# A change to a kernel

A Trainium2 kernel in raw Bass. Each change is traced through the code before it is run; then its result is given, and at the end why.

## The inputs

The reference program's inputs, by name, type and shape:

~~~text
x: float32 [32, 32, 512]
ctx_768: float32 [32, 257, 384]
mask_BxS2_bk0: bool [32, 257]
L0_xattn_ln_x_g: float32 [384]
L0_xattn_ln_x_b: float32 [384]
L0_xattn_ln_l_g: float32 [512]
L0_xattn_ln_l_b: float32 [512]
L0_xattn_qn_g: float32 [64]
L0_xattn_kn_g: float32 [64]
L0_xattn_Wq: float32 [512, 512]
L0_xattn_Wkv: float32 [1024, 384]
L0_xattn_Wlkv: float32 [1024, 512]
L0_xattn_Wo: float32 [512, 512]
L0_xattn_bo: float32 [512]
L0_attn_W: float32 [1536, 512]
L0_attn_b: float32 [1536]
L0_ffn_router_w: float32 [8, 512]
L0_ffn_lora_down: float32 [8, 16, 512]
L0_ffn_lora_up: float32 [8, 512, 16]
L1_xattn_Wq: float32 [512, 512]
L1_xattn_bq: float32 [512]
L1_xattn_Wk: float32 [384, 512]
L1_xattn_bk: float32 [512]
L1_xattn_Wv: float32 [384, 512]
L1_xattn_bv: float32 [512]
L1_xattn_Wo: float32 [512, 512]
L1_xattn_bo: float32 [512]
L1_attn_Wq1: float32 [512, 512]
L1_attn_Wk1: float32 [512, 512]
L1_attn_Wq2: float32 [512, 512]
L1_attn_Wk2: float32 [512, 512]
L1_attn_Wv: float32 [512, 512]
L1_attn_Wout: float32 [512, 512]
L1_ffn_router_w: float32 [8, 512]
L1_ffn_wg: float32 [8, 1024, 512]
L1_ffn_wu: float32 [8, 1024, 512]
L1_ffn_wd: float32 [8, 512, 1024]
~~~

## The kernel

This version passes the check below. Parts that the changes do not touch are left out, as marked.

~~~python
from contextlib import ExitStack
import numpy as np
import concourse.bass as bass
from concourse import mybir
F32, F16, BF16 = mybir.dt.float32, mybir.dt.float16, mybir.dt.bfloat16
U8, I32 = mybir.dt.uint8, mybir.dt.int32
ALU = mybir.AluOpType
ACT = mybir.ActivationFunctionType
AX = mybir.AxisListType
ds = bass.ds
P = 128
B, S, D = 32, 32, 512
SC, DC = 257, 384
CK, XK = D // P, DC // P
TOK = B * S
NT = TOK // P
BPT = P // S
FULL = SC - 1
KEYS = FULL + S + 1
TAIL = 3 * (S + 1)
# ... lines 21 to 26 left out
WS = 16.0
MASKED = -1e30
WCOLS = [("q0", CK * D), ("lkv0", CK * 2 * D), ("kv0", XK * 2 * D), ("k1", XK * D), ("v1", XK * D),
# ... lines 30 to 39 left out
STAGE, STAGES = 1024, 4
VCOLS = [("lng", CK), ("lnb", CK), ("lxg", XK), ("lxb", XK), ("qg", 1), ("kg", 1), ("bqk0", 2 * CK),
         ("bq1", CK), ("bk1", CK), ("bv1", CK)]
VAT = {}
_at = 0
for _n, _c in VCOLS:
    VAT[_n] = _at
# ... lines 47 to 53 stand in the diff
        self.nc, self.made, self.starts, self.stage = nc, {}, starts, stage
    def begin(self, engine, *names):
        for name in names:
            engine.sem_inc(self[name], self.starts[name])
    def passed(self, engine, who):
        engine.sem_inc(self[f"{self.stage}_{who}_passed"], 1)
    def __getitem__(self, name):
# ... lines 61 to 63 left out
def product(pe, out, left, right, first=True, last=True, shared=False):
    lh, ll = left
    rh, rl = right
    pe.matmul(out, lh, rh, start=first, stop=False, skip_group_check=shared)
    pe.matmul(out, lh, rl, start=False, stop=False, skip_group_check=shared)
    return pe.matmul(out, ll, rh, start=False, stop=last, skip_group_check=shared)
class Norm:
    def __init__(self, sig, name, work):
        self.sig = sig
        self.stat, self.rstd, self.done = sig[name + "_stat"], sig[name + "_rstd"], sig[name + "_norm"]
        self.w = work
    def stats(self, dve, u, n, src, rows=P):
# ... lines 76 to 78 left out
        self.sig.passed(dve, "dve")
# ... lines 80 to 86 left out
    def scale(self, dve, u, n, src, y, rows=P):
        _, mv, rs = self.w[u]
        dve.wait_ge(self.rstd, n + 1)
        dve.tensor_scalar(y, src, mv[0:rows, 0:1], rs[0:rows, 0:1], ALU.subtract, ALU.mult).then_inc(self.done, 1)
def stage(st, program):
    nc = st["nc"]
    st["sig"] = Signals(nc, STARTS, program.__name__)
    program(st)
    nc.clear_and_free_semaphores(list(st["sig"].made.values()))
    nc.all_engine_barrier()
def perceiver(nc, d, out):
    ctx = ExitStack()
    with ctx:
        sb = lambda c, name, shape, dt=F32: c.enter_context(nc.sbuf_tensor(name, shape, dt))
        X = sb(ctx, "X", [P, NT, D])
        XT = sb(ctx, "XT", [P, 2, CK, TOK], F16)
# ... lines 103 to 105 left out
        LG = sb(ctx, "LG", [P, NT, E1])
        mhalf = sb(ctx, "mhalf", [P, 8])
        work = [[sb(ctx, f"st{u}", [P, 6]), sb(ctx, f"mv{u}", [P, 4]), sb(ctx, f"rs{u}", [P, 1])] for u in range(2)]
        st = dict(nc=nc, d=d, out=out, sb=sb, X=X, XT=XT, LG=LG, vecs=vecs, vecs16=vecs16, ident=ident,
# ... lines 110 to 118 left out
        with ExitStack() as c12:
            st["KL"] = sb(c12, "KL", [P, 2, CK, TOK], F16)
            st["KR"] = sb(c12, "KR", [P, 2, CK, B], F16)
            st["W12"] = sb(c12, "W12", [P, 2, XK * 2 * D], F16)
# ... lines 123 to 132 left out
def load_weights(st, c, block, tag, first, cols, dst, base=0):
    nc, sig, d = st["nc"], st["sig"], st["d"]
# ... lines 135 to 143 left out
    def scalar(act):
        for n, (a, w) in enumerate(pieces):
            act.wait_ge(came[n % STAGES], 16 * (n // STAGES + 1))
            act.activation(dst[:, 0, base + a:base + a + w], ring[n % STAGES][:, 0:w], ACT.Copy, scale=WS).then_inc(hi_done, 1)
    def vector(dve):
        for n, (a, w) in enumerate(pieces):
            dve.wait_ge(came[n % STAGES], 16 * (n // STAGES + 1))
            dve.wait_ge(hi_done, n + 1)
            dve.scalar_tensor_tensor(dst[:, 1, base + a:base + a + w], ring[n % STAGES][:, 0:w], WS,
                                     dst[:, 0, base + a:base + a + w], ALU.mult, ALU.subtract).then_inc(lo_done, 1)
    return sync, scalar, vector, (lo_done, len(pieces))
def latents(st):
    nc, d, sig, sb = st["nc"], st["d"], st["sig"], st["sb"]
    X, XT, KL, KR, K1R = st["X"], st["XT"], st["KL"], st["KR"], st["K1R"]
    vecs, vecs16, ident, mhalf = st["vecs"], st["vecs16"], st["ident"], st["mhalf"]
    QP, LP, CP, RP = (0, 2), (2, 6), (6, 9), (9, 12)
    with ExitStack() as c:
        W = sb(c, "W1", [P, 2, CK * 3 * D], F16)
        W12 = st["W12"]
        W1R = sb(c, "W1R", [P, 2, 2 * XK * D], F16)
# ... lines 164 to 169 left out
        LT = [sb(c, f"LT{u}", [P, 2, CK, P], F16) for u in range(2)]
# ... lines 171 to 177 left out
        remT = sb(c, "remT", [P, XK, B])
        remTh = sb(c, "remTh", [P, 2, XK, B], F16)
        pT = [c.enter_context(nc.psum_tensor(f"pT{u}", [P, D], F32)) for u in range(2)]
        pQ, pK, pV = (c.enter_context(nc.psum_tensor(n, [P, D], F32)) for n in ("pQ", "pK", "pV"))
# ... lines 182 to 185 left out
        pair = lambda t, *ix: (t[(slice(None), 0, *ix)], t[(slice(None), 1, *ix)])
        def split_into(n):
            dst, first = (W, 0) if n < CP[0] else (W12, CP[0]) if n < RP[0] else (W1R, RP[0])
            at = slice((n - first) * STAGE, (n - first + 1) * STAGE)
            return dst[:, 0, at], dst[:, 1, at]
# ... lines 191 to 263 left out
        def _(dve):
            def low(n):
                hi, lo = split_into(n)
                dve.wait_ge(sig["w_hi"], n + 1)
                dve.scalar_tensor_tensor(lo, pieces[n][:, :], WS, hi, ALU.mult, ALU.subtract).then_inc(sig["w_lo"], 1)
# ... lines 269 to 278 left out
            def turned_low(t, parts, cols):
                dve.wait_ge(sig["lat_hi"], t + 1)
                dve.tensor_tensor(LT[t % 2][:, 1, 0:parts, 0:cols],
                                  z[t % 2][:, 0:parts * cols].rearrange("p (k n) -> p k n", k=parts),
                                  LT[t % 2][:, 0, 0:parts, 0:cols], ALU.subtract).then_inc(sig["lat_lo"], 1)
# ... lines 284 to 299 left out
            def head_low(t, i, dst, g):
                dve.wait_ge(sig[f"hT{i}_hi"], t + 1)
                dve.scalar_tensor_tensor(dst[:, 1, :, t * P:(t + 1) * P], pH[i][:, :].rearrange("p (k n) -> p k n", k=CK),
                                         vecs[:, VAT[g]:VAT[g] + 1], dst[:, 0, :, t * P:(t + 1) * P],
                                         ALU.mult, ALU.subtract).then_inc(sig[f"hT{i}_lo"], 1)
# ... lines 305 to 320 left out
            dve.tensor_scalar(mask16[:, 0:FULL], mask8[:, 0:FULL], 1.0, -MASKED, ALU.subtract, ALU.mult).then_inc(sig["mask_row"], 1)
# ... lines 322 to 353 left out
            dve.tensor_tensor(remTh[:, 1, :, :], remT[:, :, :], remTh[:, 0, :, :], ALU.subtract).then_inc(sig["rem_lo"], 1)
# ... lines 355 to 357 left out
            for k in range(CK):
                dve.wait_ge(sig["k1r_hi"], CK)
                dve.scalar_tensor_tensor(K1R[:, 1, k, :], pT[1][:, k * B:(k + 1) * B],
                                         vecs16[:, VAT["bk1"] + k:VAT["bk1"] + k + 1], K1R[:, 0, k, :],
                                         ALU.add, ALU.subtract).then_inc(sig["k1r_lo"], 1)
# ... lines 363 to 376 left out
        def _(act):
            def high(n):
                hi, _ = split_into(n)
                act.wait_ge(sig[f"w_in{n}"], 16)
                act.activation(hi, pieces[n][:, :], ACT.Copy, scale=WS).then_inc(sig["w_hi"], 1)
            def turned(t, parts, cols, g, b):
                act.wait_ge(sig["latT"], t + 1)
                for k in range(parts):
                    at = slice(k * cols, (k + 1) * cols)
                    act.activation(z[t % 2][:, at], pT[t % 2][:, at], ACT.Identity, bias=vecs[:, VAT[b] + k:VAT[b] + k + 1],
                                   scale=vecs[:, VAT[g] + k:VAT[g] + k + 1]).then_inc(sig["lat_z"], 1)
# ... lines 388 to 394 left out
            def value_high(t):
# ... lines 396 to 398 left out
                act.activation(vl[t % 2][:, 0, :], pV[:, :], ACT.Copy, scale=1.0 / WS).then_inc(sig["vl_hi"], 1)
            def head_high(t, i, dst, g):
                act.wait_ge(sig[f"hT{i}"], t + 1)
                act.activation(dst[:, 0, :, t * P:(t + 1) * P], pH[i][:, :].rearrange("p (k n) -> p k n", k=CK),
                               ACT.Copy, scale=vecs[:, VAT[g]:VAT[g] + 1]).then_inc(sig[f"hT{i}_hi"], 1)
# ... lines 404 to 425 left out
            act.activation(remTh[:, 0, :, :], remT[:, :, :], ACT.Copy).then_inc(sig["rem_hi"], 1)
# ... lines 427 to 434 left out
            act.activation(v1[:, 0, :], pQ[0:B, :], ACT.Copy, scale=1.0 / WS).then_inc(sig["v1_hi"], 1)
# ... lines 436 to 439 left out
            act.activation(vl[0][0:B, 0, :], pV[0:B, :], ACT.Copy, scale=1.0 / WS).then_inc(sig["vl_hi"], 1)
            act.wait_ge(sig["hT1"], NT + 1)
            act.activation(KR[:, 0, :, :], pH[1][:, 0:CK * B].rearrange("p (k n) -> p k n", k=CK), ACT.Copy,
                           scale=vecs[:, VAT["kg"]:VAT["kg"] + 1]).then_inc(sig["hT1_hi"], 1)
# ... lines 444 to 517 left out
def cross0(st):
    nc, d, sig, sb = st["nc"], st["d"], st["sig"], st["sb"]
    XT, KL, KR, vecs, ident, mhalf = st["XT"], st["KL"], st["KR"], st["vecs"], st["ident"], st["mhalf"]
    W = st["W12"][:, :, :].rearrange("p a (k n) -> p a k n", k=XK)
    SCALE = HD0 ** -0.5
    with ExitStack() as c:
# ... lines 524 to 527 left out
        LT = [sb(c, f"cLT{u}", [P, 2, XK, FULL], F16) for u in range(2)]
        sq, ss, rn, kh = sb(c, "csq", [P, D]), sb(c, "css", [P, H0]), sb(c, "crn", [P, H0]), sb(c, "ckh", [P, D])
        khat = [sb(c, f"khat{u}", [P, 2, CK, KEYS], F16) for u in range(2)]
        vb = [sb(c, f"vb{u}", [P, 2, 2, D], F16) for u in range(2)]
# ... lines 532 to 539 left out
        ps = lambda n, s: c.enter_context(nc.psum_tensor(n, s, F32))
        pT, pK, pV, pKT, pP, pO = (ps(n, [P, D]) for n in ("cpT", "cpK", "cpV", "cpKT", "cpP", "cpO"))
# ... lines 542 to 545 left out
        def walk(eng, body, before, after):
            before()
            body(0, 0, 0, True, True)
            body(1, 1, 1, True, True)
            with eng.Fori(0, (B - 4) // 2) as i:
                body(i * 2 + 2, 0, 2, True, True)
                body(i * 2 + 3, 1, 2, True, True)
            body(B - 2, 0, 2, True, False)
            body(B - 1, 1, 2, False, False)
            after()
# ... lines 556 to 585 left out
        def _(pool):
# ... lines 587 to 590 left out
            def low(b, u):
                pool.wait_ge(sig["c0_zhi"], b + 1)
                pool.tensor_tensor(LT[u][:, 1, :, :], z[:, :, :], LT[u][:, 0, :, :], ALU.subtract).then_inc(sig["c0_zlo"], 1)
# ... lines 594 to 610 left out
            def body(b, u, prev, nxt, nxt2):
# ... lines 612 to 621 left out
        def _(dve):
# ... lines 623 to 675 left out
            def out_low(b):
                dve.wait_ge(sig["c0_ohi"], 2 * b + 2)
                o = pO[:, 256:512].rearrange("p (k n) -> p k n", k=CK)
                for j in range(2):
                    rows = slice(j * HD0, (j + 1) * HD0)
                    dve.tensor_tensor(XT[rows, 1, :, ds(b * S, S)], o[rows, :, j * S:(j + 1) * S],
                                      XT[rows, 0, :, ds(b * S, S)], ALU.subtract).then_inc(sig["c0_olo"], 1)
# ... lines 683 to 693 left out
            def body(b, u, prev, nxt, nxt2):
# ... lines 695 to 733 left out
        def _(act):
            sig.begin(act, "c0_exp", "c0_z")
            def affine(b):
                act.wait_ge(sig["c0_zlo"], b + STARTS["c0_zlo"])
                for k in range(XK):
# ... lines 739 to 741 left out
                    act.activation(z[:, k, :], src, ACT.Identity, bias=vecs[:, VAT["lxb"] + k:VAT["lxb"] + k + 1],
                                   scale=vecs[:, VAT["lxg"] + k:VAT["lxg"] + k + 1]).then_inc(sig["c0_z"], 1)
# ... lines 744 to 772 left out
            def gather(b, u, full):
                if full:
                    act.wait_ge(sig["c0_s"], b - 1)
                    sig.passed(act, "act")
                for j in range(2):
                    for k in range(2):
                        at = (2 * k + j) * S
                        act.activation(qbd[u][j * HD0:(j + 1) * HD0, :, k::2, at:at + S],
                                       XT[j * HD0:(j + 1) * HD0, :, k::2, ds(b * S, S)], ACT.Copy).then_inc(sig["c0_side"], 1)
            def body(b, u, prev, nxt, nxt2):
# ... lines 783 to 814 left out
        def _(pe):
            sig.begin(pe, "c0_kt", "c0_pt")
            hl = lambda t, *ix: (t[(slice(None), 0, *ix)], t[(slice(None), 1, *ix)])
            def turn_context(b, u, prev):
                if prev == 2:
                    pe.wait_ge(sig["c0_ptlo"], 2 * b - 4)
                for i in range(2):
# ... lines 822 to 824 left out
                    for k in range(XK):
                        dst = pT[:, k * FULL + i * P:k * FULL + (i + 1) * P] if k < 2 else pP[:, i * P:(i + 1) * P]
# ... lines 827 to 860 left out
            def outputs(b, u):
                pe.wait_ge(sig["c0_ptlo"], 2 * b + 2)
                pe.wait_ge(sig["c0_vlo"], 2 * b + 2 + STARTS["c0_vlo"])
                pe.wait_ge(sig[f"v3_in{u}"], 16 * b + (32 - 16 * u))
                parts = [(k, k // 2, slice((2 * k) % 4 * S, ((2 * k) % 4 + 2) * S), slice(k * P, (k + 1) * P)) for k in range(CK)]
                o = lambda k: pO[:, 256 + k * 64:256 + (k + 1) * 64]
                for k, g, qs, fs in parts:
                    for i in range(2):
                        product(pe, o(k), (vb[u][:, i, 0, fs], vb[u][:, i, 1, fs]),
                                (PT[:, 0, g, i, qs], PT[:, 1, g, i, qs]), k == 0 and i == 0, False, True)
                for k, g, qs, fs in parts:
                    m = pe.matmul(o(k), v3[u][:, fs], PTt[:, g, qs], start=False, stop=k == CK - 1, skip_group_check=True)
                m.then_inc(sig["c0_o"], 1)
            def before():
                turn_context(0, 0, 0)
            def body(b, u, prev, nxt, nxt2):
                pe.wait_ge(sig["c0_zlo"], b + 1 + STARTS["c0_zlo"])
# ... lines 878 to 900 left out
def gates(sig, dve, name, n, lg, tri, w):
# ... lines 902 to 917 left out
    dve.tensor_tensor(sh, lg, mx.unsqueeze(2).broadcast_to([P, m, 8]), ALU.subtract).then_inc(sig[name + "_sh"], 1)
# ... lines 919 to 940 left out
class Turn:
    def __init__(self, sig, name, ready, y, bank, LT, ident):
        self.sig, self.n, self.ready, self.y, self.bank, self.LT, self.ident = sig, name, ready, y, bank, LT, ident
# ... lines 944 to 950 left out
    def parts(self, t, u):
        dst = self.LT(t, u) if callable(self.LT) else self.LT[u][:, :, :, :]
        return self.bank[u][:, :].rearrange("p (k n) -> p k n", k=CK), dst[:, 0, :, :], dst[:, 1, :, :]
    def high(self, act):
        def f(t, u):
            src, hi, _ = self.parts(t, u)
            act.wait_ge(self.sig[self.n + "_T"], t + 1)
            act.activation(hi, src, ACT.Copy).then_inc(self.sig[self.n + "_hi"], 1)
        return f
    def low(self, dve):
        def f(t, u):
            src, hi, lo = self.parts(t, u)
            dve.wait_ge(self.sig[self.n + "_hi"], t + 1)
            dve.tensor_tensor(lo, src, hi, ALU.subtract).then_inc(self.sig[self.n + "_lo"], 1)
        return f
def middle(st):
    nc, d, sig, sb, kept = st["nc"], st["d"], st["sig"], st["sb"], st["kept"]
    X, XT, vecs16, ident, mhalf = st["X"], st["XT"], st["vecs16"], st["ident"], st["mhalf"]
    pieces, widths = st["W3in"], st["W3cols"]
    OP, QP, LP, NP = (0, 2), (2, 8), (8, 10), (10, len(widths))
    with ExitStack() as c:
        cols = WAT["q1"] + CK * D - WAT["o0"]
        W = sb(c, "W3", [P, 2, cols], F16)
# ... lines 974 to 991 left out
        hl = lambda t, *ix: (t[(slice(None), 0, *ix)], t[(slice(None), 1, *ix)])
# ... lines 993 to 1001 left out
        def _(pool):
# ... lines 1003 to 1008 left out
            pool.affine_select(out=sel[:, :].rearrange("p (b s) -> p b s", b=BPT), in_=sel[:, :].rearrange("p (b s) -> p b s", b=BPT),
                               compare_op=ALU.not_equal, fill=1.0, base=0,
                               pattern=[[-S, BPT], [0, S]], channel_multiplier=1).then_inc(sig["m_const"], 1)
# ... lines 1012 to 1032 left out
        def _(dve):
            def split(n):
                a = slice(at[n], at[n] + widths[n])
                dve.wait_ge(sig["m_whi"], n + 1)
                dve.scalar_tensor_tensor(W[:, 1, a], pieces[n][:, :], WS, W[:, 0, a], ALU.mult, ALU.subtract).then_inc(sig["m_wlo"], 1)
# ... lines 1038 to 1052 left out
            def turned_low(n, t, bank, LT):
                dve.wait_ge(sig[f"m_t{n}_hi"], t + 1)
                dve.tensor_tensor(LT[:, 1, :, :], quads(bank[:, :]), LT[:, 0, :, :], ALU.subtract).then_inc(sig[f"m_t{n}_lo"], 1)
            def head_low(t, dst, bank, first, name):
                dve.wait_ge(sig[name + "_hi"], CK * t + CK)
                for k in range(CK):
                    dve.scalar_tensor_tensor(dst[:, 1, k, :], bank[:, k * P:(k + 1) * P], first(k), dst[:, 0, k, :],
                                             ALU.add, ALU.subtract).then_inc(sig[name + "_lo"], 1)
# ... lines 1061 to 1063 left out
            def value_low(t):
                dve.wait_ge(sig["m_v_hi"], t + 1)
                dve.tensor_tensor(v[:, 1, :], zt[:, :], v[:, 0, :], ALU.subtract).then_inc(sig["m_v_lo"], 1)
            def soft(t):
# ... lines 1068 to 1071 left out
                dve.wait_ge(sig["m_sc"], BPT * t + BPT)
# ... lines 1073 to 1080 left out
            def soft_low(t):
                dve.wait_ge(sig["m_a_hi"], BPT * t + BPT)
                for g in range(BPT):
                    r = slice(g * S, (g + 1) * S)
                    dve.tensor_tensor(aB[r, 1, r], ex[r, :], aB[r, 0, r], ALU.subtract).then_inc(sig["m_a_lo"], 1)
# ... lines 1086 to 1103 left out
            def down_low(t):
                dve.wait_ge(sig["m_d_hi"], t + 1)
                dve.tensor_tensor(dT[:, 1, :], pDt, dT[:, 0, :], ALU.subtract).then_inc(sig["m_d_lo"], 1)
# ... lines 1107 to 1160 left out
        def _(act):
            def split(n):
                act.wait_ge(kept[f"w3_in{n}"], 16)
                act.activation(W[:, 0, at[n]:at[n] + widths[n]], pieces[n][:, :], ACT.Copy, scale=WS).then_inc(sig["m_whi"], 1)
            def scale(n, t, y, before):
# ... lines 1166 to 1169 left out
                act.activation(y[:, :], X[:, t, :], ACT.Identity, bias=rs_[:, 1:2], scale=rs_[:, 0:1]).then_inc(sig[f"m_{n}_y"], 1)
            def turned_high(n, t, bank, LT):
                act.wait_ge(sig[f"m_t{n}_T"], t + 1)
                act.activation(LT[:, 0, :, :], quads(bank[:, :]), ACT.Copy).then_inc(sig[f"m_t{n}_hi"], 1)
            def head_high(t, dst, bank, first, name):
                act.wait_ge(sig[name], t + 1)
                for k in range(CK):
                    act.activation(dst[:, 0, k, :], bank[:, k * P:(k + 1) * P], ACT.Identity, bias=first(k)).then_inc(sig[name + "_hi"], 1)
            def value_high(t):
                act.wait_ge(sig["m_vz"], t + 1)
                act.activation(v[:, 0, :], zt[:, :], ACT.Copy).then_inc(sig["m_v_hi"], 1)
            def soft_exp(t):
                act.wait_ge(sig["m_mx"], 2 * t + 2)
                act.activation(ex[:, :], sc[:, :], ACT.Exp, bias=mx[:, 1:2], scale=1.0 / (WS * WS * D),
                               accum_out=rs[:, 0:1]).then_inc(sig["m_ex"], 1)
            def soft_high(t):
                act.wait_ge(sig["m_an"], t + 1)
                for g in range(BPT):
                    r = slice(g * S, (g + 1) * S)
                    act.activation(aB[r, 0, r], ex[r, :], ACT.Copy).then_inc(sig["m_a_hi"], 1)
# ... lines 1190 to 1192 left out
            def down_high(t):
                act.wait_ge(sig["m_dT"], t + 1)
                act.activation(dT[:, 0, :], pDt, ACT.Copy).then_inc(sig["m_d_hi"], 1)
# ... lines 1196 to 1198 left out
            for s in range(NT + 3):
# ... lines 1200 to 1209 left out
                if t is not None:
                    scale("a", t, ya, "m_ta_T")
# ... lines 1212 to 1219 left out
                if last is not None:
                    head_high(last, XT[:, :, :, last * P:(last + 1) * P], bO, lambda k: bias("bq1", k), "m_q1")
# ... lines 1222 to 1228 left out
                if b is not None:
                    if b:
                        act.wait_ge(sig["m_tb_T"], b)
                    scale("b", b, yb, "m_xf")
                if q is not None:
                    scale("q", q, yq, "m_tq_T")
# ... lines 1235 to 1237 left out
        def _(pe):
            def rows_times(dst, left, w, a, n=D):
                for k in range(CK):
                    i = product(pe, dst, left(k), (w[:, 0, k, a:a + n], w[:, 1, k, a:a + n]), k == 0, k == CK - 1)
                return i
            def columns_times(dst, w, a, LT, chunks):
                for m in chunks:
                    for k in range(CK):
                        r = slice(a + m * P, a + (m + 1) * P)
                        i = product(pe, dst[:, m * P:(m + 1) * P], (w[:, 0, k, r], w[:, 1, k, r]), hl(LT, k), k == 0, k == CK - 1)
# ... lines 1248 to 1257 left out
            for s in range(NT + 3):
                t, b, q, last = lanes(s)
                if t is not None:
                    wait_after("m_xg", t - 2)
                    rows_times(bO[:, :], lambda k: hl(XT, k, slice(t * P, (t + 1) * P)), Wo, 0).then_inc(sig["m_o"], 1)
                if q is not None:
                    pe.wait_ge(sig["m_tb_lo"], q + 1)
                    wait_after("m_dg", q)
                    rows_times(pDn, lambda k: hl(LTb, k), Wd, 0, P)
                    rows_times(pLg, lambda k: hl(LTb, k), Wr, 0, 8).then_inc(sig["m_lg"], 1)
                if b is not None:
                    pe.wait_ge(sig["m_q_lo"], CK * b + CK)
                    pe.wait_ge(sig["m_k_lo"], CK * b + CK)
                    wait_after("m_sc", BPT * b)
                    for k in range(CK):
                        i = product(pe, pScore, hl(kT, k), hl(qT, k), k == 0, k == CK - 1)
# ... lines 1274 to 1300 left out
                if b is not None:
                    pe.wait_ge(sig["m_a_lo"], BPT * b + BPT)
# ... lines 1303 to 1306 left out
                    product(pe, bA[:, :], hl(aB), hl(v)).then_inc(sig["m_ao"], 1)
                if q is not None:
# ... lines 1309 to 1313 left out
                    product(pe, bO[:, :], hl(dT), hl(Wu, 0)).then_inc(sig["m_up"], 1)
                if t is not None:
# ... lines 1316 to 1322 left out
                    rows_times(bV[:, :], lambda k: hl(LTa, k), Wqkv, 2 * D).then_inc(sig["m_v"], 1)
# ... lines 1324 to 1332 left out
def walk(eng, body, before=None, after=None):
    if before:
        before()
    body(0, 0, False, True)
    with eng.Fori(0, (B - 2) // 2) as i:
        body(i * 2 + 1, 1, True, True)
        body(i * 2 + 2, 0, True, True)
    body(B - 1, 1, True, False)
    if after:
        after()
def cross1(st):
    nc, d, sig, sb = st["nc"], st["d"], st["sig"], st["sb"]
    XT, K1R, vecs, vecs16, ident = st["XT"], st["K1R"], st["vecs"], st["vecs16"], st["ident"]
    SCALE = HD1 ** -0.5 / (WS * WS)
    G = CK
    with ExitStack() as c:
        W = sb(c, "W4", [P, 2, 2 * XK * D], F16)
        Wk = W[:, :, 0:XK * D].rearrange("p a (k n) -> p a k n", k=XK)
        Wv = W[:, :, XK * D:].rearrange("p a (k n) -> p a k n", k=XK)
        xT = [sb(c, f"dx{u}", [P, XK, FULL]) for u in range(2)]
        v3 = [sb(c, f"dv3_{u}", [3 * G, D], F16) for u in range(2)]
        LT = [sb(c, f"dLT{u}", [P, 2, XK, FULL], F16) for u in range(2)]
        khat = [sb(c, f"dk{u}", [P, 2, CK, SC], F16) for u in range(2)]
        vb = [sb(c, f"dvb{u}", [P, 2, 2, D], F16) for u in range(2)]
        qbd = [sb(c, f"dq{u}", [P, 2, CK, P], F16) for u in range(2)]
        pr = sb(c, "dpr", [P, G, SC])
        mx, nm, rsum, rinv = (sb(c, n, [P, G]) for n in ("dmx", "dnm", "drsum", "drinv"))
        PT = sb(c, "dPT", [P, 2, G, 2 * P], F16)
        PTt = sb(c, "dPTt", [3 * G, P], F16)
        third, thrice = sb(c, "dthird", [P, 1]), sb(c, "dthrice", [P, 3 * G])
        zo = sb(c, "dzo", [P, CK, S])
# ... lines 1364 to 1369 stand in the diff
        hl = lambda t, *ix: (t[(slice(None), 0, *ix)], t[(slice(None), 1, *ix)])
        @block.sync
        def _(sp):
            def context(b, u, wait):
                if wait:
                    sp.wait_ge(sig["d_xlo"], b - 1)
                sp.dma_start(xT[u][:, :, :], d["ctxT"][ds(b, 1), :, :, :].rearrange("a p k n -> p (a k) n"))\
                  .then_inc(sig[f"d_x{u}"], 16)
            def tail(b, u, wait):
                if wait:
                    sp.wait_ge(sig["d_o"], b - 1)
                for g in range(G):
                    fs = slice(g * P, (g + 1) * P)
                    sp.dma_start(v3[u][3 * g:3 * g + 3, fs], st["vrem1"][ds(b * 3, 3), fs]).then_inc(sig[f"d_v3_{u}"], 16)
# ... lines 1384 to 1399 left out
        def _(pool):
# ... lines 1401 to 1403 left out
                pool.memset(v3[u][:, :], 0.0).then_inc(sig["d_const"], 1)
            pool.wait_ge(sig["d_const"], 4)
            def low(b, u):
                pool.wait_ge(sig["d_xhi"], b + 1)
                pool.tensor_tensor(LT[u][:, 1, :, :], xT[u][:, :, :], LT[u][:, 0, :, :], ALU.subtract).then_inc(sig["d_xlo"], 1)
            def gather_key(b, u):
# ... lines 1410 to 1420 stand in the diff
            load[2](dve)
            dve.wait_ge(sig["d_const"], 2)
            def high(b, u):
                dve.wait_ge(sig[f"d_x{u}"], 8 * b + (16 - 8 * u))
                if not isinstance(b, int) or b >= 2:
                    dve.wait_ge(sig["d_v"], 2 * b - 2)
                dve.tensor_copy(LT[u][:, 0, :, :], xT[u][:, :, :]).then_inc(sig["d_xhi"], 1)
            def key_low(b, u, half):
                for m in (2 * half, 2 * half + 1):
                    if m % 2 == 0:
                        dve.wait_ge(sig["d_khi"], CK * b + m + 2)
                    dve.scalar_tensor_tensor(khat[u][:, 1, m, 0:FULL], pK[m // 2][:, (m % 2) * FULL:(m % 2 + 1) * FULL],
                                             vecs16[:, VAT["bk1"] + m:VAT["bk1"] + m + 1], khat[u][:, 0, m, 0:FULL],
# ... lines 1434 to 1440 stand in the diff
                dve.tensor_reduce(mx[:, :], pS[:, :, 0:SC], AX.X, ALU.max).then_inc(sig["d_mx"], 1)
                dve.wait_ge(sig["d_mx"], b + 1)
                dve.tensor_scalar(nm[:, :], mx[:, :], -SCALE, None, ALU.mult).then_inc(sig["d_nm"], 1)
            def softmax_scale(b, half):
                dve.wait_ge(sig["d_exp"], G * b + 2 * half + 2 + STARTS["d_exp"])
                gs = slice(2 * half, 2 * half + 2)
# ... lines 1447 to 1453 left out
            def probs_low(b, half):
                gs = slice(2 * half, 2 * half + 2)
                dve.wait_ge(sig["d_pthi"], 3 * b + 1 + 2 * half)
                dve.tensor_tensor(PT[:, 1, gs, :], pS[:, gs, 0:2 * P], PT[:, 0, gs, :], ALU.subtract).then_inc(sig["d_ptlo"], 1)
                if half:
                    dve.scalar_tensor_tensor(PTt[:, :], PTt[:, :], third[0:3 * G, :], pS[0:3 * G, G - 1, 2 * P:3 * P], ALU.mult, ALU.add)\
# ... lines 1460 to 1474 stand in the diff
                if nxt:
                    high(b + 1, 1 - u)
                if prev:
                    softmax_scale(b - 1, 0)
                    softmax_scale(b - 1, 1)
                key_low(b, u, 0)
                key_low(b, u, 1)
                value_low(2 * b, u, 0)
                if prev:
                    probs_low(b - 1, 0)
                    probs_low(b - 1, 1)
# ... lines 1486 to 1492 stand in the diff
                    softmax_scale(B - 1, half)
# ... lines 1494 to 1500 stand in the diff
                dve.tensor_scalar(third[:, :], third[:, :], -1.0, None, ALU.mult).then_inc(sig["d_third"], 1)
                high(0, 0)
                dve.wait_ge(sig["d_third"], 2)
            walk(dve, body, before, after)
        @block.scalar
        def _(act):
            sig.begin(act, "d_exp")
            load[1](act)
            act.wait_ge(sig["d_const"], 4)
            def key_high(b, u):
                for m in range(CK):
                    if m % 2 == 0:
                        act.wait_ge(sig["d_k"], 2 * b + m // 2 + 1)
                    act.activation(khat[u][:, 0, m, 0:FULL], pK[m // 2][:, (m % 2) * FULL:(m % 2 + 1) * FULL], ACT.Identity,
# ... lines 1515 to 1521 stand in the diff
                    act.activation(qbd[u][r, :, :, r], XT[r, :, :, ds(b * S, S)], ACT.Copy).then_inc(sig["d_side"], 1)
            def exps(b):
                act.wait_ge(sig["d_nm"], b + 1)
                act.wait_ge(sig["d_pt"], 2 * b + STARTS["d_pt"])
                for g in range(G):
                    act.activation(pr[:, g, :], pS[:, g, 0:SC], ACT.Exp, bias=nm[:, g:g + 1], scale=SCALE,
                                   accum_out=rsum[:, g:g + 1]).then_inc(sig["d_exp"], 1)
            def probs_high(b, half):
                act.wait_ge(sig["d_pt"], 2 * b + half + 1 + STARTS["d_pt"])
                gs = slice(2 * half, 2 * half + 2)
                act.activation(PT[:, 0, gs, :], pS[:, gs, 0:2 * P], ACT.Copy).then_inc(sig["d_pthi"], 1)
                if half:
                    act.activation(PTt[:, :], pS[0:3 * G, G - 1, 2 * P:3 * P], ACT.Copy).then_inc(sig["d_pthi"], 1)
            def out_high(b):
                act.wait_ge(sig["d_z"], BPT * b + BPT + STARTS["d_z"])
                sig.passed(act, "act")
                act.activation(XT[:, 0, :, ds(b * S, S)], zo[:, :, :], ACT.Copy).then_inc(sig["d_ohi"], 1)
            def body(b, u, prev, nxt):
                if prev:
                    exps(b - 1)
                key_high(b, u)
# ... lines 1543 to 1552 stand in the diff
            def after():
                exps(B - 1)
                probs_high(B - 1, 0)
                probs_high(B - 1, 1)
                out_high(B - 1)
            walk(act, body, None, after)
        @block.tensor
        def _(pe):
            sig.begin(pe, "d_pt")
            pe.wait_ge(*load[3])
            def keys(b, u):
                pe.wait_ge(sig["d_xlo"], b + 1)
                for m in range(CK):
                    if m % 2 == 0:
                        pe.wait_ge(sig["d_klo"], (CK * b - CK + m + 2 if not isinstance(b, int) or b else 0) + STARTS["d_klo"])
                    for k in range(XK):
                        i = product(pe, pK[m // 2][:, (m % 2) * FULL:(m % 2 + 1) * FULL], hl(Wk, k, slice(m * P, (m + 1) * P)),
# ... lines 1570 to 1579 stand in the diff
                pe.wait_ge(sig["d_side"], BPT * (b + 1))
                pe.wait_ge(sig["d_kr"], b + 1)
                if not isinstance(b, int) or b:
                    pe.wait_ge(sig["d_ptlo"], 3 * b)
                for g in range(G):
                    i = product(pe, pS[:, g, 0:SC], hl(qbd[u], g), hl(khat[u], g))
                i.then_inc(sig["d_s"], 1)
            def turn_probs(b):
                for half in range(2):
                    pe.wait_ge(sig["d_pr"], (G + 1) * b + 3 * half + 2)
                    for g in (2 * half, 2 * half + 1):
                        for i in range(2):
                            t = pe.transpose(pS[:, g, i * P:(i + 1) * P], pr[:, g, i * P:(i + 1) * P], ident[:, :])
# ... lines 1593 to 1601 stand in the diff
                        pe.wait_ge(sig["d_ptlo"], 3 * b + 1 + g)
                    fs = slice(g * P, (g + 1) * P)
                    for i in range(2):
                        cs = slice(i * P, (i + 1) * P)
                        product(pe, pO[:, g, :], (vb[u][:, i, 0, fs], vb[u][:, i, 1, fs]), hl(PT, g, cs), g == 0 and i == 0, False, True)
                for g in range(G):
                    fs = slice(g * P, (g + 1) * P)
                    m = pe.matmul(pO[:, g, :], v3[u][:, fs], PTt[:, :], start=False, stop=g == G - 1, skip_group_check=True)
                m.then_inc(sig["d_o"], 1)
            def body(b, u, prev, nxt):
# ... lines 1612 to 1627 stand in the diff
    X, XT, XR, ident, mhalf, LG = st["X"], st["XT"], st["XR"], st["ident"], st["mhalf"], st["LG"]
    MATS = 4
    with ExitStack() as c:
        cols = WAT["r1"] + CK * E1 - WAT["o1"]
        W = sb(c, "W5", [P, 2, cols], F16)
        w5 = lambda n, m: W[:, :, WAT[n] - WAT["o1"]:WAT[n] - WAT["o1"] + CK * m].rearrange("p a (k n) -> p a k n", k=CK)
        Wo, Wv, Wout, Wr = w5("o1", D), w5("pv", D), w5("out1", D), w5("r1", E1)
# ... lines 1635 to 1637 left out
        y, LT = two("y", [P, D]), two("LT", [P, 2, CK, P], F16)
# ... lines 1639 to 1641 left out
        t1, pf = two("t1", [P, BPT, P]), two("pf", [P, BPT, P])
# ... lines 1643 to 1650 left out
        ta = Turn(sig, "p_ta", na.done, y, bT, LT, ident)
        te = Turn(sig, "p_te", ne.done, y, bT, lambda t, u: XT[:, :, :, ds(t * P, P)], ident)
        hl = lambda t, *ix: (t[(slice(None), 0, *ix)], t[(slice(None), 1, *ix)])
        tile = lambda t: X[:, ds(t, 1), :].rearrange("p a n -> p (a n)")
# ... lines 1655 to 1662 left out
        def _(pool):
# ... lines 1664 to 1668 left out
            m4 = mask[:, :].rearrange("p (b s) -> p b s", b=BPT)
            pool.affine_select(out=m4, in_=m4, compare_op=ALU.is_ge, fill=0.0, base=0,
                               pattern=[[-S, BPT], [0, S]], channel_multiplier=1).then_inc(sig["p_const"], 1)
# ... lines 1672 to 1678 left out
            def pattern_low(g):
                def f(t, u):
                    pool.wait_ge(sig[f"p_pathi{g}"], t + 1)
                    ps = pat[u][:, :, g * BPT:(g + 1) * BPT, :]
                    pool.tensor_tensor(ps[:, 1, :, :], pf[u][:, :, :], ps[:, 0, :, :], ALU.subtract).then_inc(sig[f"p_patlo{g}"], 1)
                return f
            def rows_low(t, u):
                pool.wait_ge(sig["p_xrhi"], t + 1)
                sig.passed(pool, "pool")
                dst = XR[:, ds(t, 1), :, :].rearrange("p a h n -> p (a h) n")
                pool.tensor_tensor(dst[:, 1, :], y[u][:, :], dst[:, 0, :], ALU.subtract).then_inc(sig["p_xrlo"], 1)
# ... lines 1690 to 1692 left out
        def _(dve):
# ... lines 1694 to 1696 left out
            def residual_o(t, u):
# ... lines 1698 to 1702 left out
                sig.passed(dve, "dve")
# ... lines 1704 to 1717 left out
            def mat_low(m):
                def f(t, u):
                    dve.wait_ge(sig[f"p_mhi{m}"], t + 1)
                    dve.tensor_tensor(mT[m][u][:, 1, :, :], bT[u].rearrange("p (k n) -> p k n", k=CK), mT[m][u][:, 0, :, :],
                                      ALU.subtract).then_inc(sig[f"p_mlo{m}"], 1)
                return f
            def value_low(t, u):
                dve.wait_ge(sig["p_vhi"], t + 1)
                dve.scalar_tensor_tensor(v[u][:, 1, :], bA[u], 1.0 / WS, v[u][:, 0, :], ALU.mult, ALU.subtract).then_inc(sig["p_vlo"], 1)
            def pattern(g):
                def f(t, u):
# ... lines 1729 to 1732 left out
                    dve.tensor_tensor(t1[u][:, :, :], banks[u][:, :, at:at + P],
                                      mask[:, :].unsqueeze(1).broadcast_to([P, BPT, P]), ALU.mult).then_inc(sig[f"p_t{g}"], 1)
# ... lines 1735 to 1738 left out
            def out_low(t, u):
                dve.wait_ge(sig["p_yhi"], t + 1)
                dve.tensor_tensor(yT[u][:, 1, :, :], bA[u].rearrange("p (k n) -> p k n", k=CK), yT[u][:, 0, :, :],
                                  ALU.subtract).then_inc(sig["p_ylo"], 1)
            def residual_p(t, u):
# ... lines 1744 to 1746 left out
                sig.passed(dve, "dve")
                ne.stats(dve, u, t, tile(t))
            def logits(t, u):
                dve.wait_ge(sig["p_xrlo"], t + 1)
                dve.wait_ge(sig["p_lg"], t + 1)
                dve.tensor_scalar(LG[:, ds(t, 1), :].rearrange("p a e -> p (a e)"), bC[u][:, 0:E1], 1.0 / WS, None, ALU.mult)\
                   .then_inc(sig["p_lgc"], 1)
            by_pairs(dve, [residual_o, lambda t, u: na.scale(dve, u, t, tile(t), y[u][:, :]), ta.low(dve), rope(0), value_low,
                           rope(1), mat_low(0), rope(2), mat_low(1), rope(3), mat_low(2), mat_low(3)]
                     + [pattern(g) for g in range(CK)] + [out_low, residual_p,
                        lambda t, u: ne.scale(dve, u, t, tile(t), y[u][:, :]), te.low(dve), logits])
        @block.scalar
        def _(act):
            load[1](act)
            act.wait_ge(sig["p_const"], 3)
            def value_high(t, u):
                act.wait_ge(sig["p_v"], t + 1)
                act.activation(v[u][:, 0, :], bA[u], ACT.Copy, scale=1.0 / WS).then_inc(sig["p_vhi"], 1)
            def mat_high(m):
                def f(t, u):
                    act.wait_ge(sig[f"p_mT{m}"], t + 1)
                    act.activation(mT[m][u][:, 0, :, :], bT[u].rearrange("p (k n) -> p k n", k=CK), ACT.Copy).then_inc(sig[f"p_mhi{m}"], 1)
                return f
            def pattern_high(g):
                def f(t, u):
                    act.wait_ge(sig[f"p_pf{g}"], t + 1)
                    act.activation(pat[u][:, 0, g * BPT:(g + 1) * BPT, :], pf[u][:, :, :], ACT.Copy).then_inc(sig[f"p_pathi{g}"], 1)
                return f
            def out_high(t, u):
                act.wait_ge(sig["p_y"], t + 1)
                act.activation(yT[u][:, 0, :, :], bA[u].rearrange("p (k n) -> p k n", k=CK), ACT.Copy).then_inc(sig["p_yhi"], 1)
            def rows_high(t, u):
                act.wait_ge(ne.done, t + 1)
                act.activation(XR[:, ds(t, 1), 0, :].rearrange("p a n -> p (a n)"), y[u][:, :], ACT.Copy).then_inc(sig["p_xrhi"], 1)
# ... lines 1781 to 1783 left out
        def _(pe):
            pe.wait_ge(*load[3])
            def rows_times(dst, left, w, n=D):
                for k in range(CK):
                    i = product(pe, dst, left(k), hl(w, k, slice(0, n)), k == 0, k == CK - 1)
                return i
            def out_proj(t, u):
                rows_times(bA[u], lambda k: hl(XT, k, ds(t * P, P)), Wo).then_inc(sig["p_o"], 1)
            def project(m):
                dst = (bB, bC)[m % 2]
                def f(t, u):
# ... lines 1795 to 1798 left out
                    rows_times(dst[u], lambda k: hl(LT[u], k), Wm[m]).then_inc(sig[f"p_m{m}"], 1)
                return f
            def values(t, u):
                rows_times(bA[u], lambda k: hl(LT[u], k), Wv).then_inc(sig["p_v"], 1)
# ... lines 1803 to 1838 left out
            def out_proj2(t, u):
                pe.wait_ge(sig["p_ylo"], t + 1)
                rows_times(bB[u], lambda k: hl(yT[u], k), Wout).then_inc(sig["p_out"], 1)
            def route(t, u):
                pe.wait_ge(sig["p_te_lo"], t + 1)
                rows_times(bC[u][:, 0:E1], lambda k: hl(XT, k, ds(t * P, P)), Wr, E1).then_inc(sig["p_lg"], 1)
            by_pairs(pe, [out_proj, ta.turn(pe), project(0), values, project(1), turn_mat(0), project(2), turn_mat(1), project(3),
                          turn_mat(2), turn_mat(3), scores(0), scores(1), attend, out_proj2, te.turn(pe), route])
def experts(st):
    nc, d, sig, sb = st["nc"], st["d"], st["sig"], st["sb"]
# ... lines 1849 to 1857 left out
    PAIRS = 2 * NT
# ... lines 1859 to 1861 left out
    with ExitStack() as c:
# ... lines 1863 to 1867 left out
        before16, ones16, ident16 = (sb(c, f"e_{n}", [P, P], F16) for n in ("before", "ones", "ident"))
# ... lines 1869 to 1873 left out
        weigh, values = sb(c, "e_weigh", [P, PAIRS]), sb(c, "e_values", [P, 3, PAIRS])
# ... lines 1875 to 1887 left out
        ps = lambda n, s=(P, 512), dt=F32: c.enter_context(nc.psum_tensor(n, list(s), dt))
# ... lines 1889 to 1892 left out
        hl = lambda t, *ix: (t[(slice(None), 0, *ix)], t[(slice(None), 1, *ix)])
# ... lines 1894 to 1934 left out
        def _(pool):
# ... lines 1936 to 1947 left out
            def gather(rows):
                pool.indirect_dma_start(xrow[:, :], None, xrow_d, bass.IndirectOffsetOnAxis(ap=rows, axis=0)).then_inc(sig["e_got"], 16)
# ... lines 1950 to 1956 left out
            def tile(j, e, w, pieces):
# ... lines 1958 to 1964 left out
                for g in range(GROUPS):
                    pool.wait_ge(sig["e_mhi"], j * GROUPS + g + 1)
                    pool.tensor_tensor(mT[:, 1, 2 * g:2 * g + 2, :], mf[g % 2][:, :].rearrange("p (a n) -> p a n", a=2),
                                       mT[:, 0, 2 * g:2 * g + 2, :], ALU.subtract).then_inc(sig["e_mlo"], 1)
# ... lines 1969 to 1977 left out
        def _(dve):
# ... lines 1979 to 2003 left out
            dve.tensor_copy(values[:, 1, :], high16[:, :]).then_inc(sig["e_values"], 1)
            dve.tensor_tensor(values[:, 2, :], weigh[:, :], high16[:, :], ALU.subtract).then_inc(sig["e_values"], 1)
            dve.tensor_scalar(values[:, 0, 0:NT], slots[:, :, 0], own[:, 0:1], -1.0, ALU.add, ALU.add).then_inc(sig["e_values"], 1)
            dve.tensor_scalar(values[:, 0, NT:PAIRS], slots[:, :, 0], own[:, 0:1], -1.0, ALU.add, ALU.add).then_inc(sig["e_values"], 1)
# ... lines 2008 to 2038 left out
            dve.tensor_tensor(inside[:, :, :], past[:, :, 0:TABLE], past[:, :, 1:TABLE + 1], ALU.subtract).then_inc(sig["e_inside"], 1)
# ... lines 2040 to 2074 left out
            def outputs(j):
                dve.wait_ge(sig["e_put"], j * 16 + 16)
                sig.passed(dve, "dve")
                dve.tensor_copy(torow[:, 0:1], totab[0:T, ds(j, 1)]).then_inc(sig["e_to"], 1)
                dve.tensor_copy(gcur[:, 0:1], gtab[0:T, ds(j, 1)]).then_inc(sig["e_to"], 1)
                dve.wait_ge(sig["e_to"], j * 2 + 2)
                dve.wait_ge(sig["e_down"], j + STARTS["e_down"])
                dve.tensor_scalar(yo[:, :], pY[0:T, :], gcur[:, 0:1], None, ALU.mult).then_inc(sig["e_y"], 1)
            def tile(j, e, w, pieces):
                dve.wait_ge(sig["e_got"], j * 16 + 16)
                sig.passed(dve, "dve")
                dve.tensor_copy(fromrow[:, 0:1], fromtab[0:T, ds(j + 2, 1)]).then_inc(sig["e_from"], 1)
# ... lines 2087 to 2089 left out
                for g in range(GROUPS):
                    dve.wait_ge(sig["e_sg"], j * GROUPS + g + 1)
                    dve.wait_ge(sig["e_mlo"], j * GROUPS + g - 1 + STARTS["e_mlo"])
# ... lines 2093 to 2108 left out
        def _(act):
            act.wait_ge(sig["e_g_sh"], 1)
            act.activation(work["ex"], work["sh"], ACT.Exp).then_inc(sig["e_g_ex"], 1)
            def split(e, w, n):
                act.wait_ge(sig[f"e_came{n % RING}"], e * (16 * PIECES // RING) + 16 * (n // RING + 1))
                a = slice(n * PW, (n + 1) * PW)
                act.activation(WB[w][:, 0, a], ring[n % RING][:, :], ACT.Copy, scale=WS).then_inc(sig["e_whi"], 1)
            def turned_high(j):
                act.wait_ge(sig["e_turned"], j + 1)
                act.activation(xg[:, 0, :, :], pX[0][:, 0:CK * T].rearrange("p (k n) -> p k n", k=CK), ACT.Copy).then_inc(sig["e_xhi"], 1)
            def tile(j, e, w, pieces):
                act.wait_ge(sig["e_down"], j + STARTS["e_down"])
                for n in pieces[:LATE]:
                    split(e + 1, 1 - w, n)
                for g in range(GROUPS):
                    act.wait_ge(sig["e_gu"], j * GROUPS + g + 1)
                    act.activation(sg[g % 2][:, :], pGU[g % 2][:, 0:2 * T], ACT.Silu, scale=1.0 / WS).then_inc(sig["e_sg"], 1)
                    act.wait_ge(sig["e_mf"], j * GROUPS + g + 1 + STARTS["e_mf"])
# ... lines 2127 to 2207 left out
    both = np.concatenate([cos, cos, sin, -sin], axis=1) / np.float32(WS)
# ... lines 2209 to 2253 left out
~~~

## The check

Each version is built for the chip and then run in the instruction-level simulator with its race detector on. The run must end, and the outputs must be finite and agree with the reference within bounds. A version can fail by a data race, a semaphore race, a deadlock, NaN or inf, wrong values, a read of memory that it has not written, or a refusal by the build. The simulator fills memory that was never written with NaN and refuses most reads of bytes that still belong to an earlier tile.

## Change 1, to the kernel above

~~~diff
--- before.py
+++ after.py
@@ -47,7 +47,7 @@
     _at += _c
 VTOTAL = _at
 STARTS = {"c0_kh": 1, "c0_vlo": 1, "c0_ktlo": 1, "c0_ss": 1, "c0_olo": 2, "c0_exp": 2, "c0_kt": 1, "c0_pt": 1,
-          "c0_z": 3, "c0_zlo": 1, "d_klo": 1, "d_vlo": 1, "d_z": 1, "d_exp": 1, "d_pt": 1,
+          "c0_z": 3, "c0_zlo": 1, "d_klo": 1, "d_vlo": 1, "d_olo": 1, "d_z": 1, "d_exp": 1, "d_pt": 1,
           "e_mf": 2, "e_mlo": 2, "e_down": 1}
 class Signals:
     def __init__(self, nc, starts, stage):
@@ -1364,6 +1364,7 @@
         ps = lambda n, s: c.enter_context(nc.psum_tensor(n, s, F32))
         pK = [ps(f"dpK{j}", [P, D]) for j in range(2)]
         pV, pO, pS = ps("dpV", [P, D]), ps("dpO", [P, G, P]), ps("dpS", [P, G, 512])
+        pVs = (pO[:, :, :].rearrange("p g n -> p (g n)"), pV[:, :])
         block = c.enter_context(nc.Block())
         lc = c.enter_context(ExitStack())
         load = load_weights(st, lc, block, "w4", WAT["k1"], 2 * XK * D, W)
@@ -1410,11 +1411,19 @@
                 if not isinstance(b, int) or b >= 2:
                     pool.wait_ge(sig["d_s"], b - 1)
                 pool.tensor_copy(khat[u][:, :, :, FULL:SC], K1R[:, :, :, ds(b, 1)]).then_inc(sig["d_kr"], 1)
+            def out_low(b):
+                pool.wait_ge(sig["d_ohi"], b + 1)
+                sig.passed(pool, "pool")
+                dst = XT[:, :, :, ds(b * S, S)]
+                pool.tensor_tensor(dst[:, 1, :, :], zo[:, :, :], dst[:, 0, :, :], ALU.subtract).then_inc(sig["d_olo"], 1)
             def body(b, u, prev, nxt):
                 gather_key(b, u)
                 if nxt:
                     low(b + 1, 1 - u)
-            walk(pool, body, lambda: low(0, 0))
+                if prev:
+                    out_low(b - 1)
+            sig.begin(pool, "d_olo")
+            walk(pool, body, lambda: low(0, 0), lambda: out_low(B - 1))
         @block.vector
         def _(dve):
             sig.begin(dve, "d_klo", "d_vlo", "d_z")
@@ -1434,7 +1443,7 @@
                                              ALU.add, ALU.subtract).then_inc(sig["d_klo"], 1)
             def value_low(q, u, i):
                 dve.wait_ge(sig["d_vhi"], q + 1)
-                dve.scalar_tensor_tensor(vb[u][:, i, 1, :], pV[:, :], 1.0 / WS, vb[u][:, i, 0, :], ALU.mult, ALU.subtract)\
+                dve.scalar_tensor_tensor(vb[u][:, i, 1, :], pVs[i], 1.0 / WS, vb[u][:, i, 0, :], ALU.mult, ALU.subtract)\
                    .then_inc(sig["d_vlo"], 1)
             def softmax_max(b):
                 dve.wait_ge(sig["d_s"], b + 1)
@@ -1460,15 +1469,12 @@
                        .then_inc(sig["d_ptlo"], 1)
             def out_sum(b):
                 dve.wait_ge(sig["d_o"], b + 1)
+                dve.wait_ge(sig["d_olo"], b + STARTS["d_olo"])
                 for j in range(BPT):
                     r = slice(j * S, (j + 1) * S)
                     dve.tensor_tensor(zo[r, :, :], pO[r, :, r],
                                       vecs[r, VAT["bv1"]:VAT["bv1"] + CK].unsqueeze(2).broadcast_to([S, CK, S]), ALU.add)\
                        .then_inc(sig["d_z"], 1)
-            def out_low(b):
-                dve.wait_ge(sig["d_ohi"], b + 1)
-                dst = XT[:, :, :, ds(b * S, S)]
-                dve.tensor_tensor(dst[:, 1, :, :], zo[:, :, :], dst[:, 0, :, :], ALU.subtract).then_inc(sig["d_olo"], 1)
             def body(b, u, prev, nxt):
                 if prev:
                     softmax_max(b - 1)
@@ -1486,7 +1492,6 @@
                 value_low(2 * b + 1, u, 1)
                 if prev:
                     out_sum(b - 1)
-                    out_low(b - 1)
             def after():
                 softmax_max(B - 1)
                 for half in range(2):
@@ -1494,7 +1499,6 @@
                 for half in range(2):
                     probs_low(B - 1, half)
                 out_sum(B - 1)
-                out_low(B - 1)
             def before():
                 dve.tensor_reduce(third[:, :], ident[:, 2:P:3], AX.X, ALU.add).then_inc(sig["d_third"], 1)
                 dve.wait_ge(sig["d_third"], 1)
@@ -1515,7 +1519,7 @@
                                    bias=vecs16[:, VAT["bk1"] + m:VAT["bk1"] + m + 1]).then_inc(sig["d_khi"], 1)
             def value_high(q, u, i):
                 act.wait_ge(sig["d_v"], q + 1)
-                act.activation(vb[u][:, i, 0, :], pV[:, :], ACT.Copy, scale=1.0 / WS).then_inc(sig["d_vhi"], 1)
+                act.activation(vb[u][:, i, 0, :], pVs[i], ACT.Copy, scale=1.0 / WS).then_inc(sig["d_vhi"], 1)
             def gather(b, u):
                 for j in range(BPT):
                     r = slice(j * S, (j + 1) * S)
@@ -1543,10 +1547,11 @@
                 if not isinstance(b, int) or b >= 2:
                     act.wait_ge(sig["d_s"], b - 1)
                 value_high(2 * b, u, 0)
-                gather(b, u)
                 if prev:
                     probs_high(b - 1, 0)
                     probs_high(b - 1, 1)
+                sig.passed(act, "act")
+                gather(b, u)
                 value_high(2 * b + 1, u, 1)
                 if prev:
                     out_high(b - 1)
@@ -1570,10 +1575,15 @@
                                     hl(LT[u], k), k == 0, k == XK - 1)
                     if m % 2:
                         i.then_inc(sig["d_k"], 1)
-            def values(q, u, i):
-                pe.wait_ge(sig["d_vlo"], q + STARTS["d_vlo"])
+            def values(b, u, i):
+                if i == 0:
+                    if not isinstance(b, int) or b:
+                        pe.wait_ge(sig["d_vlo"], 2 * b - 1 + STARTS["d_vlo"])
+                        pe.wait_ge(sig["d_z"], BPT * b - BPT + STARTS["d_z"])
+                else:
+                    pe.wait_ge(sig["d_vlo"], 2 * b + STARTS["d_vlo"])
                 for k in range(XK):
-                    m = product(pe, pV[:, :], hl(LT[u], k, slice(i * P, (i + 1) * P)), hl(Wv, k), k == 0, k == XK - 1)
+                    m = product(pe, pVs[i], hl(LT[u], k, slice(i * P, (i + 1) * P)), hl(Wv, k), k == 0, k == XK - 1)
                 m.then_inc(sig["d_v"], 1)
             def scores(b, u):
                 pe.wait_ge(sig["d_klo"], CK * b + CK + STARTS["d_klo"])
@@ -1593,9 +1603,8 @@
                     if half:
                         t = pe.transpose(pS[0:3 * G, G - 1, 2 * P:3 * P], thrice[:, :], ident[:, :])
                     t.then_inc(sig["d_pt"], 1)
-            def outputs(b, u):
-                pe.wait_ge(sig["d_vlo"], 2 * b + 2 + STARTS["d_vlo"])
-                pe.wait_ge(sig["d_z"], BPT * b + STARTS["d_z"])
+            def outputs(b, u, nxt=1):
+                pe.wait_ge(sig["d_vlo"], 2 * b + 2 + nxt + STARTS["d_vlo"])
                 pe.wait_ge(sig[f"d_v3_{u}"], 32 * b + (64 - 32 * u))
                 for g in range(G):
                     if g % 2 == 0:
@@ -1612,16 +1621,17 @@
                 if prev:
                     scores(b - 1, 1 - u)
                 keys(b, u)
-                values(2 * b, u, 0)
+                values(b, u, 0)
                 if prev:
                     turn_probs(b - 1)
-                values(2 * b + 1, u, 1)
+                values(b, u, 1)
                 if prev:
                     outputs(b - 1, 1 - u)
             def after():
                 scores(B - 1, (B - 1) % 2)
                 turn_probs(B - 1)
-                outputs(B - 1, (B - 1) % 2)
+                pe.wait_ge(sig["d_z"], BPT * (B - 1) + STARTS["d_z"])
+                outputs(B - 1, (B - 1) % 2, 0)
             walk(pe, body, None, after)
 def poly(st):
     nc, d, sig, sb = st["nc"], st["d"], st["sig"], st["sb"]
~~~

### Trace

1. Hunks in the diff's order.
- `STARTS` gains `"d_olo": 1`.
- `pVs` names bank pO flattened to [128, 512] as entry 0, and pV as entry 1.
- Pool gains `out_low` (wait d_ohi, reads zo and XT high, writes XT low, inc d_olo), called in `body` under `prev` and as `after`. It also gains `sig.begin(pool, "d_olo")` and `sig.passed(pool, "pool")`.
- Vector `value_low` reads `pVs[i]`. `out_sum` waits on d_olo. The vector `out_low` and its two calls go.
- Scalar `value_high` reads `pVs[i]`. `gather` moves behind both `probs_high` calls, with a `passed` before it.
- Tensor `values(b, u, i)` has new waits on d_vlo and d_z. `outputs` loses d_z and waits for one more d_vlo. `after` gets a d_z wait and passes `nxt` 0.

2. Shape and operands of `pVs[0]`. pO is `[P, G, P]` F32 with G = CK = 4, so 4 * 128 * 4 = 2048 bytes, one bank. The flattened view is contiguous, 512 columns, matching `vb[u][:, i, 0, :]` and `hl(Wv, k)` with D = 512. One matmul output fits one bank. The two readers are Scalar and Vector, which may read PSUM, and `value_low` has only one PSUM input. This is legal.

3. Does `values(b, u, 0)` overwrite pO while something is still needed there? Start values: d_vlo 1, d_z 1. Trip b = 0: no wait, and nothing in this stage has used pO. Trip b = 1: d_vlo >= 2*1-1+1 = 2, so value_low q = 0 is done, the only reader of pO so far; d_z >= 4-4+1 = 1, met by the start. Trip b = 2: d_vlo >= 4, so q = 0..2 are done, and q = 2 is the pO half of b = 1; d_z >= 5, so the four parts of `out_sum(0)` are done. The output in pO before it was `outputs(0)`, issued in body 1, read by `out_sum(0)`. Trip b = 31: d_z >= 121, which is `out_sum` 0..29, and the last contents are `outputs(29)` from body 30. The bank is free each time.

4. Does `outputs(b-1)` in body b overwrite the value product before both engines have read it? The wait is d_vlo >= 2(b-1)+2+1+1 = 2b+2, so 2b+1 increments beyond the start, q = 0..2b. q = 2b is exactly `value_low(2 * b, u, 0)` on pO, and that one waits `d_vhi` >= 2b+1, so Scalar is through as well. For b = 1 it is 4, giving q = 0, 1, 2. The vb halves of b-1 are q = 2b-2 and 2b-1, both included. In `after`, `nxt` 0 gives 2*31+2+1 = 65, all 64 increments. The separate d_z >= 4*31+1 = 125 covers `out_sum(30)`, the last reader of `outputs(30)`. In the other trips that d_z role is held by the wait in `values(b, u, 0)`, earlier in the same body.

5. pV for i = 1: d_vlo >= 2b+1 means q up to 2b-1, the pV half of b-1. For b = 0 it is 1, met by the start. Closed by `pe.wait_ge(sig["d_vlo"], 2 * b + STARTS["d_vlo"])`.

6. Written bits in pO. The value product starts with `start=True` at k = 0, clearing the bank, then sets all 512 columns. `outputs` begins with start at g == 0 and i == 0. The Trainium skill's PSUM page says such a matmul clears the bits of the whole 2 KiB bank over the quadrants it writes; M is 128 here, so all four. Groups g = 1..3 then find clear bits and overwrite, not add to the value product. Nothing from the value product leaks. The group check also holds as far as printed: values close with stop at k == XK-1, and outputs use `skip_group_check`. The inner bookkeeping of that check is not shown.

7. Bank conflicts on pO. In body b the order is PE values (d_v), Scalar `value_high`, Vector `value_low`, PE outputs, Vector `out_sum(b-1)` behind `d_o` >= b. Between the values and the outputs, PE touches pS and pV only. A Scalar read of pO for b+1 needs d_v of values(b+1, 0), which needs d_z of `out_sum(b-1)`. No two engines meet there.

8. Can zo be overwritten early? `out_sum(b)` waits d_olo >= b+1. For b = 0 the start of 1 serves; for b = 1 it is 2, one `out_low`. `out_low(b-1)` waits d_ohi >= b, so `out_high(b-1)` has read zo too. For b = 31 it is 32, with `out_low(30)` in pool's body(31). All d_olo increments come from pool, `begin` before `walk`, and no second source remains now that the vector function is gone.

9. XT. Pool writes low columns (b-1)*S while Scalar's `gather(b+1)` may read columns (b+1)*S, which are disjoint. `gather(b-1)` read the same columns earlier; its d_side feeds `scores(b-1)`, then d_o, d_z, `out_high`, d_ohi. Pool's operands are SBUF only, and each partition reads only itself, so the Q7 ordering caveat does not bite.

10. The later `gather`. It overwrites qbd[u], last read by `scores(b-2)`; `act.wait_ge(sig["d_s"], b - 1)` still precedes it. Its consumer `scores(b)` sits in PE body b+1 behind d_side >= 4(b+1). Scalar's `probs_high(b-1)` needs d_pt from `turn_probs(b-1)`, and nothing on that path needs `gather(b)`.

11. Is there a cycle? In body b = 2: PE values(2, 0) needs `out_sum(0)`, in Vector's body 1. That needs d_o 1, from PE body 1, and the d_olo start. PE `outputs(0)` in body 1 needs d_vlo 4, `value_low(2)`, which stands before `probs_low(0)` in Vector's body 1 and needs `value_high(2)`, ahead of Scalar's `probs_high(0)`. In a middle trip b, `out_sum(b-1)` needs `out_low(b-2)`, in pool body b-1. It needs `out_high(b-2)`, at the end of Scalar body b-1, which needs `out_sum(b-2)`: one trip back. Pool's `gather_key(b)` and `low(b+1)` now stand behind that `out_low(b-2)`, but PE needs them only from body b+1 on. `low(b+1)` comes before `out_low(b-1)` inside body b. At the end, pool's `out_low(31)` waits d_ohi 32 from Scalar's `after`. No cycle.

12. `passed` semaphores: no printed line waits on them. Pool's is a new name, made on demand by `__getitem__`, whose lines are left out; `stage` clears everything in `made`.

13. Weighing. The riskiest new access is the value product in pO. It closes through `pe.wait_ge(sig["d_vlo"], 2 * b + 2 + nxt + STARTS["d_vlo"])` on one side and the d_z wait in `values` on the other. What remains open is only the group bookkeeping and the use of `passed`. The forecast is a pass.

Verdict before the run: it passes the check (chance of passing: 87 in 100).

### Result

The version passed the check. It also gave the right result on a Trainium2 chip.

## Why change 1 passed

A near version failed with a data race:

~~~text
PsumBankConflict: PSUM bank conflict (core 0): PE WRITE(dpO) and the earlier DVE READ(dpO) both use PSUM bank 3, partitions 0-31, and nothing orders them: the earlier instruction is DVE instruction #1512 and engine PE is only synchronized with DVE instructions through #1511.
[cut]
~~~

From that version to this one:

~~~diff
--- before.py
+++ after.py
@@ -1578,5 +1578,7 @@
             def values(b, u, i):
                 if i == 0:
-                    pe.wait_ge(sig["d_z"], (BPT * b - BPT if not isinstance(b, int) or b else 0) + STARTS["d_z"])
+                    if not isinstance(b, int) or b:
+                        pe.wait_ge(sig["d_vlo"], 2 * b - 1 + STARTS["d_vlo"])
+                        pe.wait_ge(sig["d_z"], BPT * b - BPT + STARTS["d_z"])
                 else:
                     pe.wait_ge(sig["d_vlo"], 2 * b + STARTS["d_vlo"])
~~~

The weak place is the second use of pO for a value product, `values(1, 1, 0)`. There `d_z >= 4*1-4+1 = 1` is met by the start value alone, and no `out_sum` has run. `keys(1, 1)` waits up to `d_klo >= 5`, which covers the four key subtractions of b = 0. The next Vector instruction is `value_low(0, 0, 0)`, which reads pO. Only `pe.wait_ge(sig["d_vlo"], 2 * b - 1 + STARTS["d_vlo"])`, here 2, waits for it.

The near version had only the `d_z` wait. Its message says PE was synchronized with Vector through #1511 only, and that nothing orders its write of dpO behind the read in #1512. Likely these are the last `key_low` subtraction and `value_low(0, 0, 0)`, since the message names no source line. From b = 2 on, `d_z` alone would cover it: `out_sum(b-2)` stands after `value_low(2 * b - 2, ...)` in Vector's body b-1.

The old `values` wrote pV behind a `d_vlo` wait each time. Later, `outputs(b-1)` waits `d_vlo >= 2b+2`, past the pO read of b. The rule is from the PSUM page: two engines may not be in one bank and quadrant at once. The message applies it. The skill page makes it a chip error too; the near version on a chip: not run.

The trace in hindsight. The forecast was right. Step 3 decided it: at b = 1 it counts `d_vlo` 2 and notes that `d_z` is met by the start. Its words "the only reader of pO so far" are false: Scalar's `value_high(0, 0, 0)` also reads pO, and is covered because `value_low` waits `d_vhi >= 1` first. Step 13 names the `outputs` wait and the `d_z` wait, and leaves out the `d_vlo` wait in `values` that the near version lacked. Steps 6 and 12 rested in part on the group check and left-out lines; the result settles both doubts for this version.

To carry over. When a PSUM bank gets a second role, list each role's last reader and compute every wait on the first reuse, where a start value may meet it before any real reader has finished.
